# A change to a kernel

A Trainium2 kernel in raw Bass. Each change is traced through the code before it is run; then its result is given, and at the end why.

## The inputs

The reference program's inputs, by name, type and shape:

~~~text
x: float32 [6250, 256]
src: int32 [106250]
dst: int32 [106250]
L0_gnn_W1: float32 [256, 256]
L0_gnn_b1: float32 [256]
L0_gnn_W2: float32 [256, 256]
L0_gnn_b2: float32 [256]
L0_mix_W_qkv: float32 [256, 384]
L0_mix_W_out: float32 [128, 256]
L0_mix_b_out: float32 [256]
L0_ffn_W1: float32 [256, 1024]
L0_ffn_b1: float32 [1024]
L0_ffn_Wg: float32 [1024, 8]
L0_ffn_bg: float32 [8]
L0_ffn_Wd: float32 [8, 1024, 256]
L0_ffn_bd: float32 [8, 256]
L1_gnn_W_self: float32 [256, 256]
L1_gnn_W_neigh: float32 [256, 256]
L1_gnn_b: float32 [256]
L1_mix_w_qkv: float32 [256, 768]
L1_mix_b_qkv: float32 [768]
L1_mix_norm_g: float32 [256]
L1_mix_norm_b: float32 [256]
L1_mix_w_fc1: float32 [256, 768]
L1_mix_b_fc1: float32 [768]
L1_mix_w_fc2: float32 [768, 256]
L1_mix_b_fc2: float32 [256]
L1_ffn_sW1: float32 [256, 256]
L1_ffn_sb1: float32 [256]
L1_ffn_sW2: float32 [256, 128]
L1_ffn_sb2: float32 [128]
L1_ffn_sW3: float32 [128, 256]
L1_ffn_sb3: float32 [256]
L1_ffn_eW1: float32 [4, 256, 128]
L1_ffn_eb1: float32 [4, 128]
L1_ffn_eW2: float32 [4, 128, 64]
L1_ffn_eb2: float32 [4, 64]
L1_ffn_eW3: float32 [4, 64, 256]
L1_ffn_eb3: float32 [4, 256]
L1_ffn_gW: float32 [256, 4]
L1_ffn_gb: float32 [4]
~~~

## The kernel

This version passes the check below. Parts that the changes do not touch are left out, as marked.

~~~python
import itertools
from contextlib import ExitStack
import concourse.bass as bass
from concourse import mybir
F32 = mybir.dt.float32
BF16 = mybir.dt.bfloat16
I32 = mybir.dt.int32
ALU = mybir.AluOpType
ACT = mybir.ActivationFunctionType
AX = mybir.AxisListType
P = 128
N = 6250
D = 256
E = 106250
T = -(-N // P)
# ... lines 16 to 20 left out
RING = 16
# ... lines 22 to 24 left out
NE = 8
HC = HID // P
REG = (T + 1) * P
JUNK = NE * REG
ZERO = JUNK + P
# ... lines 30 to 35 left out
    def __init__(self, eng, sem, per=0):
        self.eng, self.sem, self.per, self.base, self.k = eng, sem, per, 0, 0
# ... lines 38 to 45 left out
class Step:
    def __init__(self, sem, depth=2):
        self.sem, self.depth = sem, depth
    def after(self, t):
        return self.sem, t + 1 + self.depth
    def room(self, t):
        return self.sem, t + 1
# ... lines 53 to 66 left out
def build(nc, A, out):
    with ExitStack() as ctx:
# ... lines 69 to 71 left out
        def sem(name, keep=False):
            s = nc.alloc_semaphore(name=name)
            if not keep:
                stage_sems.append(s)
            return s
# ... lines 77 to 82 left out
        XN = sb("XN", [P, T * D])
        AR = sb("AR", [P, T * D + T * (D + 1)])
        ACC = AR[:, 0:T * D]
# ... lines 86 to 90 left out
        work = sb("work", [P, 2048])
# ... lines 92 to 97 left out
        ident = sb("ident", [P, P])
# ... lines 99 to 105 left out
        dinv = sb("dinv", [P, T])
# ... lines 107 to 113 left out
        ps = [ctx.enter_context(nc.psum_tensor(f"ps{b}", [P, 512], F32)) for b in range(8)]
# ... lines 115 to 138 left out
        def stats_of(v, x, s_chain):
            def part(t, b):
                v.bn_stats(mv[:, bass.ds(t, 1), :].rearrange("p t c -> p (t c)"), x[:, bass.ds(t * D, D)]).then_inc(s_chain, 1)
# ... lines 142 to 190 left out
        g0 = wreg[:, 1024:1536].rearrange("p (c n) -> p c n", c=2)
# ... lines 192 to 200 left out
        LG = [0, 4, 12, 24, 36, T]
        KG = [0, 12, 24, 36, 44, T - 1]
        XC = [(q, min(q + 4, T)) for q in range(0, T, 4)]
        XA = 4
# ... lines 205 to 219 left out
        def steps(prefix, names):
            return [Step(sem(prefix + n)) for n in names.split()]
        def col(t):
            return bass.ds(t * D, D)
        def to_table(sp, n, h, s_tab):
            with sp.Fori(0, T) as i:
                sp.wait_ge(*h.after(i))
                sp.dma_start(table[n][bass.ds(i * P, P), :], ACC[:, bass.ds(i * D, D)]).then_inc(s_tab, 16)
            sp.wait_ge(s_tab, T * 16)
        with nc.Block() as block:
            s_x = [sem(f"x_in{q}") for q in range(5)]
            s_es, s_ed, s_sp, s_dp, s_cst, s_iota = (sem(n) for n in ("src_in", "dst_in", "src_pad", "dst_pad", "consts", "iotas"))
            s_oh, s_hs, s_pf, s_ci, s_cn, s_lb, s_sh = (sem(n) for n in "one_hot hist prefix chunk counted lower shifted".split())
            s_cg = [sem(f"chunk_row{b}") for b in range(CG)]
            s_vr = [sem(f"visit_rows{k}") for k in range(VC)]
            s_ds, s_tot, s_cv, s_vf, s_vt = (sem(n) for n in ("ds", "tot", "cv", "vf", "vt"))
            s_key, s_srt = sem("sort_key"), sem("sorted")
            s_at, s_ad, s_v0, s_lnf, s_ve, s_sl = (sem(n) for n in ("at", "ad", "v0", "lnf", "ve", "sl"))
            s_ln, s_tp, s_xt, s_mm, s_kc, s_hc = (sem("a_" + n) for n in "ln tp xt mm kc hc".split())
            s_w, s_wc, s_sa, s_sd, s_tab = (sem("a_" + n) for n in "w wc scaled_a scaled_v tab".split())
            s_km, s_p, s_sub, s_ex, s_dv = (sem("c_" + n) for n in "km p sub ex dinv".split())
            @block.sync
            def _(sp):
# ... lines 243 to 251 left out
                def x_group(q):
                    t0, t1 = LG[q], min(LG[q + 1], T - 1)
                    sp.dma_start(xv[:, t0:t1, :], A["x"][t0 * P:t1 * P, :].rearrange("(t p) d -> p t d", p=P)).then_inc(s_x[q], 16)
# ... lines 255 to 271 left out
                def to_table0(t):
# ... lines 273 to 276 left out
                    sp.dma_start(table[0][t * P:(t + 1) * P, :], ACC[:, t * D:(t + 1) * D]).then_inc(s_tab, 16)
# ... lines 278 to 290 left out
            def _(g):
                g.memset(e_i[:, 1, KC - 1, :], PAD_DST).then_inc(s_cst, 1)
                g.memset(e_i[:, 0, KC - 1, :], 0).then_inc(s_cst, 1)
                g.memset(XN[:, (T - 1) * D:T * D], 0.0).then_inc(s_cst, 1)
# ... lines 295 to 302 left out
                g.memset(ident[:, :], 0.0).then_inc(s_cst, 1)
# ... lines 304 to 316 left out
                for t in range(T):
                    if t >= CG:
                        g.wait_ge(s_cn, t - CG + 1)
                    g.indirect_dma_start(out=cgat[t % CG], out_offset=None, in_=dst_pad,
                                         in_offset=bass.IndirectOffsetOnAxis(ap=cidx[:, t:t + 1].bitcast(I32), axis=0)).then_inc(s_cg[t % CG], 16)
# ... lines 322 to 329 left out
            def _(a):
# ... lines 331 to 334 left out
                def h_copy(t):
                    a.wait_ge(s_kc, t + 1)
                    a.copy(ACC[:, t * D:(t + 1) * D], ps[5 + t % 3][:, 0:D]).then_inc(s_hc, 1)
                def scale(ts):
                    for t in ts:
# ... lines 340 to 342 left out
                        a.activation(h, h, ACT.Copy, scale=dinv[:, t:t + 1]).then_inc(s_sa, 1)
# ... lines 344 to 347 left out
                for t in range(T + 3):
                    if t + 3 < T:
                        ln(t + 3)
                    if t < T:
# ... lines 352 to 354 left out
                        a.copy(xT[t % 3], ps[t % 2][:, 0:D]).then_inc(s_xt, 1)
# ... lines 356 to 360 left out
                for j in range(XA):
                    t0, t1 = XC[j]
                    a.wait_ge(s_sub, j + 1)
                    a.activation(Kt[:, t0:t1, :], Kt[:, t0:t1, :], ACT.Exp).then_inc(s_ex, 1)
            @block.tensor
            def _(pe):
# ... lines 367 to 375 left out
                def search(t):
# ... lines 377 to 383 left out
                    if t == 43:
                        pe.wait_ge(s_key, 1)
                        for q, rep in enumerate((key, cnt0, first0, iota[:, 0:T])):
                            pe.transpose(ps[3][0:T, q * P:(q + 1) * P], rep, ident[:, :]).then_inc(s_srt, 1)
# ... lines 388 to 411 left out
                for c in range(2):
                    ins = pe.transpose(ps[3][:, c * P:(c + 1) * P], wq[:, c, :], ident[:, :])
# ... lines 414 to 416 left out
                pe.transpose(ps[1][:, 0:P], kmax, ident[:, :]).then_inc(s_p, 1)
                pe.wait_ge(s_km, 2)
                pe.matmul(ps[1][:, P:2 * P], nmat, ident[:, :], start=True, stop=True).then_inc(s_p, 1)
                def visit_list(k):
# ... lines 421 to 423 left out
                    for a in range(2):
                        pe.transpose(ps[(0, 2)[k % 2]][:, a * P:a * P + P], vst[:, (2 * (k % 2) + a) * P:(2 * (k % 2) + a + 1) * P],
                                     ident[:, :]).then_inc(s_vt, 1)
                pe.wait_ge(s_hc, T)
                for k in range(VC):
                    if 1 <= k <= XA:
                        pe.wait_ge(s_ex, k)
                        for t in range(*XC[k - 1]):
# ... lines 432 to 434 left out
            def _(v):
# ... lines 436 to 463 left out
                def stats(t):
                    if t in LG:
                        v.wait_ge(s_x[LG.index(t)], 32 if t == LG[4] else 16)
                    v.bn_stats(mv[:, t, :], XN[:, t * D:(t + 1) * D]).then_inc(s_sl, 1)
# ... lines 468 to 480 left out
                def search(t):
# ... lines 482 to 523 left out
                    if t == 43:
                        t49 = gsml[:, T:2 * T]
                        link(v.tensor_scalar(t49, deg[:, :], 1.0, None, ALU.add))
                        rsqrt(v, link, t49, dinv[:, :], gsml[:, 0:T], T)
# ... lines 528 to 551 left out
                for t in range(T + 2):
# ... lines 553 to 557 left out
                    for g, t0, t1 in ((2, 2, 8), (3, 12, 18), (4, 23, 30)):
                        if t0 <= t < t1:
                            for u in range(LG[g] + 2 * (t - t0), min(LG[g] + 2 * (t - t0) + 2, LG[g + 1])):
                                stats(u)
                        if t == t1:
# ... lines 563 to 576 left out
                for t0, t1 in XC[0:XA + 1]:
                    v.tensor_tensor(Kt[:, t0:t1, :], Kt[:, t0:t1, :], kmax.unsqueeze(1).broadcast_to([P, t1 - t0, P]), ALU.add).then_inc(s_sub, 1)
# ... lines 579 to 586 left out
                for k in range(VC):
                    for t in left[3 * k:3 * k + 3]:
                        h = ACC[:, t * D:(t + 1) * D]
                        v.tensor_scalar(h, h, dinv[:, t:t + 1], None, ALU.mult).then_inc(s_sd, 1)
# ... lines 591 to 593 left out
                    at = 2 * (k % 2) * P
                    v.tensor_copy(vst[:, at:at + P], e_i[:, 0, k, :]).then_inc(s_vf, 1)
                    v.tensor_scalar(vst[:, at + P:at + 2 * P], e_i[:, 1, k, :], tv[:, k:k + 1], None, ALU.add).then_inc(s_vf, 1)
# ... lines 597 to 603 left out
        def turns(first, last, side, visit):
            for i in range(first, last):
                x0, x1 = bound(i), bound(i + 1)
                for q in range(max(x1 - x0, QN)):
                    if q < QN:
                        side(i, q)
                    if x0 + q < x1:
                        visit(x0 + q)
                side(i, QN)
# ... lines 613 to 623 stand in the diff
            if LAG <= i <= 2 * LAG - 2:
# ... lines 625 to 643 stand in the diff
            @block.sync
            def _(sp):
                load_bias(sp, b_row, A["L0_gnn_b1"], s_bias)
                load_bias(sp, b_row2, A["L0_mix_b_out"], s_bias)
                def x_tile(s):
                    if s == T - 1:
                        sp.dma_start(xr[s % 3][0:LAST], A["x"][(T - 1) * P:N, :]).then_inc(s_x[s % 3], 16)
                    else:
                        t = loads(mybir.EngineType.SP, slot[0:1, s:s + 1], T - 2)[0]
                        sp.dma_start(xr[s % 3], A["x"][bass.ds(t * P, P), :]).then_inc(s_x[s % 3], 16)
                x_tile(0)
                x_tile(1)
                for s in range(T):
                    if s + 2 < T:
                        if s > 0:
                            sp.wait_ge(*bw.after(s - 1))
                        x_tile(s + 2)
                    sp.wait_ge(*bh.after(s))
                    t = loads(mybir.EngineType.SP, slot[0:1, s:s + 1], T - 1)[0]
                    sp.dma_start(table[1][bass.ds(t * P, P), :], ACC[:, bass.ds(t * D, D)]).then_inc(s_tab, 16)
                sp.wait_ge(s_tab, T * 16)
            @block.gpsimd
# ... lines 666 to 673 stand in the diff
            def _(a):
# ... lines 675 to 681 stand in the diff
                    ins.then_inc(s_abs, 1)
                    a.wait_ge(s_abs, Q + 1)
                    a.activation(hot[Q % 4], hot[Q % 4], ACT.Relu, scale=-1.0, bias=one[:, :]).then_inc(s_hot, 1)
                def visit(x):
                    if x % 4 == 3 and x // 4 + 3 < VIS // 4:
                        one_hot(x // 4 + 3)
                def side(i, q):
                    s, j = i - 1, XA + i
                    if q == 1 and j < len(XC):
                        if i > 0:
                            a.wait_ge(s_ks, i)
                        a.activation(Kt[:, XC[j][0]:XC[j][1], :], Kt[:, XC[j][0]:XC[j][1], :], ACT.Exp).then_inc(s_ke, 1)
# ... lines 694 to 711 stand in the diff
                def visit(x):
# ... lines 713 to 725 stand in the diff
                        pe.wait_ge(s_kv, 1)
                        for c in range(2):
                            ins = pe.transpose(ps[4][:, c * P:(c + 1) * P], pxn[:, c * P:(c + 1) * P], ident[:, :])
                    if n == 1:
                        pe.wait_ge(s_kv, 2)
                        for c in range(2):
                            ins = pe.matmul(ps[6][:, 0:P], wv[:, c, :], pxT[:, c, :], start=c == 0, stop=c == 1)
                    if n == 2:
                        pe.wait_ge(s_kv, 3)
                        ins = pe.matmul(ps[4][:, 0:D], cT, wout, start=True, stop=True)
                    if n == 3:
                        pe.wait_ge(s_kv, 4)
                        for c in range(2):
                            ins = pe.matmul(ps[6][:, c * D:(c + 1) * D], wqT[:, c * P:(c + 1) * P], m1, start=True, stop=True)
# ... lines 740 to 776 stand in the diff
                held = {}
# ... lines 778 to 786 stand in the diff
                            v.tensor_tensor(acc, acc, pair(y), ALU.add).then_inc(s_av, 1)
                def tile_of(t):
                    return loads(mybir.EngineType.DVE, slot[0:1, t:t + 1], T - 1)[0]
                link = Chain(v, s_kl)
                def fold(n):
                    v.wait_ge(s_kp, n + 1)
                    if n == 0:
                        link(v.reciprocal(nmax, ps[6][:, 0:1]))
                        link(v.tensor_scalar(pxn, ps[4][:, 0:D], nmax, 32.0 ** -0.5, ALU.mult, ALU.mult))
# ... lines 796 to 801 left out
                    if n == 3:
                        link(v.tensor_copy(m1, ps[4][:, 0:D]))
                    if n == 4:
                        link(v.tensor_copy(wreg[:, 1024:1536], ps[6][:, :]))
                    v.sem_inc(s_kv, 1)
                def side(i, q):
                    s = i - 1
                    if q == 10 and XA + i + 1 < len(XC):
                        t0, t1 = XC[XA + i + 1]
# ... lines 811 to 824 stand in the diff
                        v.scalar_tensor_tensor(b_x1, b_z, 0.0, XN[:, bass.ds(held["s"] * D, D)], ALU.max, ALU.add).then_inc(bx1.sem, 1)
                    if q == 6 and has(s):
                        v.wait_ge(*bx1.after(s))
                        v.wait_ge(s_x[s % 3], 16 * (s // 3 + 1))
                        if s >= 16:
                            v.wait_ge(*r.after(s - 16))
                        v.tensor_tensor(x1_of(s), b_x1, xr[s % 3], ALU.add).then_inc(bw.sem, 1)
                    for m in mix_steps(i, q, 4):
                        v.wait_ge(*bw.after(m))
                        v.tensor_tensor(x1_of(m), x1_of(m), b_row2, ALU.add).then_inc(rb.sem, 1)
                    for m in mix_steps(i, q, 5):
# ... lines 836 to 847 stand in the diff
        bgr, i8 = wreg[:, 3136:3144], wreg[:, 3144:3152]
        ltri = wreg[:, 3152:3152 + P]
        ones = wreg[:, 3280:3280 + P]
        valid, junk_row = wreg[:, 3408:3408 + T], wreg[:, 3457:3457 + T]
        cnt = wreg[:, 3506:3514]
        pcol = wreg[:, 3514:3515]
        HR0 = 20736
        hr = [AR[:, HR0 + b * HID:HR0 + (b + 1) * HID] for b in range(3)]
        hT = AR[:, HR0 + 3 * HID:HR0 + 4 * HID]
        bdtab = AR[:, HR0:HR0 + NE * D]
        XW0 = 16384
        XW = [AR[:, XW0 + b * HC * D:XW0 + (b + 1) * HC * D] for b in range(2)]
        XH, XHT = AR[:, 12544:12544 + HID], AR[:, 13568:13568 + HID]
        xy = AR[:, 14592:14592 + D]
        xbd = [AR[:, 14848 + b * D:14848 + (b + 1) * D] for b in range(2)]
        xoff, xexp = work[0:1, 1840:1840 + NB1].bitcast(I32), work[0:1, 1880:1880 + NB1].bitcast(I32)
        dq, av8, xkey, xsel = (work[:, 1920 + 8 * q:1928 + 8 * q] for q in range(4))
        avm, xkm = (work[:, 1952 + q:1953 + q] for q in range(2))
        xall = work[:, 1960:1960 + BLK]
# ... lines 867 to 869 left out
        def wd_of(e):
            return AR[:, e * HC * D:(e + 1) * HC * D] if e < WDN else XW[e - WDN]
        def has_block(k):
            return 0 <= k < NB1
        f_row, f_xT, zbuf = work[:, 0:D], work[:, D:2 * D], work[:, 1536:1536 + D]
        hot = [mring[:, :], work[:, 512:1024], work[:, 1024:1536]]
        banks = [0, 1, 2, 5]
        l8, key8, sel8, rnk8 = (work[:, 1792 + 8 * q:1800 + 8 * q] for q in range(4))
        m1x, km, posv = (work[:, 1824 + q:1825 + q] for q in range(3))
# ... lines 879 to 905 left out
        s_gr = [sem(f"f_g{u}") for u in range(RING // 2)]
        s_mv, s_av, s_abs, s_hot = (sem("f_" + n) for n in "visit added abs hot".split())
        srow, ftp, fxt, ffm, fhb, fgl, ft8, fht, flg, fsl, fpf, fps = (
            Step(sem("f_" + n), 1) for n in "srow tp xt mm hb gl t8 ht lg sl pf pos".split())
        s_w, s_k, s_kc, s_ns, s_sl, s_ps = (sem("f_" + n) for n in "w k kc norm route place".split())
# ... lines 911 to 913 left out
        xt8, xcp, xmm, xyb = (Step(sem("x_" + n), 1) for n in "t8 cp mm yb".split())
        s_pk, s_xh, s_xy, s_ti, s_zr, s_z = (sem("x_" + n) for n in "pick rows y_out tail_i zero_row zeros".split())
        s_xw = [sem(f"x_wd{b}") for b in range(2)]
        s_tz = sem("x_tail_zero")
        with nc.Block() as block:
            @block.sync
            def _(sp):
# ... lines 921 to 930 left out
                for i in range(T + 4):
                    k = i - 12
                    if has_block(k):
                        sp.wait_ge(s_pk, NPICK * (k + 1))
                        at = sp.value_load(xoff[0:1, k:k + 1], min_val=0, max_val=JUNK - P)
# ... lines 936 to 939 left out
                        sp.dma_start(XH, h_sorted[bass.ds(at, P), :]).then_inc(s_xh, 16)
                        sp.wait_ge(xmm.sem, k)
                        sp.dma_start(XW[k % 2].rearrange("p (k n) -> p k n", n=D),
                                     A["L0_ffn_Wd"][bass.ds(e, 1)].rearrange("e (k p) n -> p (e k) n", p=P)).then_inc(s_xw[k % 2], 16)
                        sp.wait_ge(xyb.sem, k)
                        sp.dma_start(xbd[k % 2], A["L0_ffn_bd"][bass.ds(e, 1)].rearrange("e n -> (e n)").partition_broadcast(P)
# ... lines 946 to 963 left out
            def _(g):
# ... lines 965 to 975 left out
                def visit(x):
                    u = x % RING
                    if x >= RING and x % 2 == 0:
                        g.wait_ge(s_mv, (x + 2 - RING) // 2)
                    g.indirect_dma_start(out=rows[:, u * D:(u + 1) * D], out_offset=None, in_=table[1],
                                         in_offset=bass.IndirectOffsetOnAxis(ap=src_idx[:, x:x + 1], axis=0)).then_inc(s_gr[u // 2], 16)
                def side(i, q):
                    f = i - 6
                    if q == 6 and has(f):
                        g.wait_ge(*fps.after(f))
                        g.wait_ge(*fgl.after(f))
                        g.indirect_dma_start(out=h_sorted, out_offset=bass.IndirectOffsetOnAxis(ap=idx_stage[:, f % 3:f % 3 + 1], axis=0),
                                             in_=hr[f % 3], in_offset=None).then_inc(s_sc[f % 3], 16)
                    if q == 17 and i == T:
                        g.wait_ge(s_mv, VIS // 2)
                        g.memset(zrow, 0.0).then_inc(s_zr, 1)
                turns(0, T + 6, side, visit)
                g.wait_ge(s_ti, 1)
                g.wait_ge(s_zr, 1)
                for e in range(NE):
                    g.indirect_dma_start(out=h_sorted, out_offset=bass.IndirectOffsetOnAxis(ap=tail_i[:, e:e + 1], axis=0),
# ... lines 997 to 1001 left out
            def _(a):
                start(a, fgl, fht)
                def one_hot(Q):
                    if Q >= 3:
                        a.wait_ge(s_mv, 2 * Q - 4)
                    for k in range(4):
                        ins = a.activation(hot[Q % 3][:, k * P:(k + 1) * P], iota[:, :], ACT.Abs, scale=-1.0,
                                           bias=dst_rel[:, 4 * Q + k:4 * Q + k + 1])
                    ins.then_inc(s_abs, 1)
                    a.wait_ge(s_abs, Q + 1)
                    a.activation(hot[Q % 3], hot[Q % 3], ACT.Relu, scale=-1.0, bias=one[:, :]).then_inc(s_hot, 1)
                def visit(x):
                    if x % 4 == 3 and x // 4 + 2 < VIS // 4:
                        one_hot(x // 4 + 2)
                def side(i, q):
                    f, k = i - 3, i - 13
                    if q == 11 and has_block(k):
                        a.wait_ge(*xt8.after(k))
                        a.wait_ge(*xmm.room(k))
                        a.copy(XHT[:, 0:512], ps[3][:, :])
                        a.copy(XHT[:, 512:1024], ps[4][:, :]).then_inc(xcp.sem, 1)
# ... lines 1023 to 1025 left out
                    if q == 16 and has(f):
                        a.wait_ge(*ft8.after(f))
                        a.wait_ge(*flg.room(f))
                        a.copy(hT[:, 0:512], ps[3][:, :])
                        a.copy(hT[:, 512:1024], ps[4][:, :]).then_inc(fht.sem, 1)
# ... lines 1031 to 1033 left out
                turns(0, T + 5, side, visit)
            @block.tensor
            def _(pe):
                start(pe, ftp, ffm, ft8, flg, fpf, xt8, xmm)
                pe.wait_ge(s_k, 8)
                def visit(x):
                    Q = x // 4
                    if x % 4 == 0:
                        pe.wait_ge(s_hot, Q + 1)
                    if x % 2 == 0:
                        if x >= 2 * len(banks):
                            pe.wait_ge(s_av, x + 2 - 2 * len(banks))
                        pe.wait_ge(s_gr[x % RING // 2], x // RING * 32 + 32)
                    ins = pe.matmul(pair(x), hot[Q % 3][:, x % 4 * P:(x % 4 + 1) * P],
                                    rows[:, x % RING * D:(x % RING + 1) * D], start=True, stop=True)
                    if x % 2 == 1:
                        ins.then_inc(s_mv, 1)
                def side(i, q):
                    s, f, b = i - 2, i - 3, i - 13
                    if q in (9, 10) and has_block(b):
# ... lines 1054 to 1059 left out
                        for k in range(4 * (q - 9), 4 * (q - 8)):
                            ins = pe.transpose(ps[3 + k // 4][:, k % 4 * P:(k % 4 + 1) * P], XH[:, k * P:(k + 1) * P], ident[:, :])
# ... lines 1062 to 1093 left out
                    if q == 8 and has(s):
# ... lines 1095 to 1097 left out
                        pe.transpose(ps[7][:, D + P:2 * D], f_row[:, P:D], ident[:, :]).then_inc(ftp.sem, 1)
# ... lines 1099 to 1113 left out
            def _(v):
                start(v, srow, fxt, fhb, fsl, fps, xyb)
                link = Chain(v, s_kc)
                held = {}
# ... lines 1118 to 1125 left out
                def visit(x):
                    if x % RING == 0:
                        held["cols"] = loads(mybir.EngineType.DVE, acc_at[0:1, x:x + RING], (T - 1) * D)
                    if x % 2 == 1:
                        v.wait_ge(s_mv, x // 2 + 1)
                        for y in (x - 1, x):
                            acc = ACC[:, bass.ds(held["cols"][y % RING], D)]
                            if y > 0:
                                v.wait_ge(s_av, y)
                            v.tensor_tensor(acc, acc, pair(y), ALU.add).then_inc(s_av, 1)
                def tile_of(t):
                    return loads(mybir.EngineType.DVE, slot[0:1, t:t + 1], T - 1)[0]
                def residual(s, k):
                    if k > 0 or s > 0:
                        v.wait_ge(s_ns, NS * s + k)
                    if k == 0:
# ... lines 1142 to 1144 left out
                        v.wait_ge(s_av, bound(s + 1) if s < T - 1 else VIS)
                        v.scalar_tensor_tensor(zbuf, ACC[:, bass.ds(t * D, D)], dinv[:, bass.ds(t, 1)], b_row, ALU.mult,
                                               ALU.add).then_inc(s_ns, 1)
                    elif k == 1:
                        v.scalar_tensor_tensor(held["x"], zbuf, 0.0, held["x"], ALU.max, ALU.add).then_inc(s_ns, 1)
                    elif k < NORM + 2:
                        norm(v, k - 2, held["x"], n_stats, n_w).then_inc(s_ns, 1)
                    else:
                        v.wait_ge(*ftp.room(s))
                        v.tensor_scalar(f_row, held["x"], n_w[:, 0:1], n_w[:, 3:4], ALU.subtract, ALU.mult).then_inc(s_ns, 1)
# ... lines 1155 to 1176 left out
                def place(f, k):
# ... lines 1178 to 1190 left out
                    if k == 4:
                        v.tensor_copy(pos_all[:, bass.ds(tile_of(f), 1)], idx_stage[:, f % 3:f % 3 + 1]).then_inc(s_ps, 1)
# ... lines 1193 to 1213 left out
                def side(i, q):
# ... lines 1215 to 1262 left out
        with nc.Block() as block:
            s_v, s_a, s_bp, s_bt, s_bd = (sem("e_" + n) for n in "v a bp table bd".split())
            mxg, sm = gsml[:, 0:T], gsml[:, T:2 * T]
            c1, c2, ex, y = steps("e_", "c1 c2 ex y")
            t8 = Step(sem("e_t8"), 4)
# ... lines 1268 to 1270 left out
            def _(sp):
                load_bias(sp, bdtab, A["L0_ffn_bd"].rearrange("e n -> (e n)"), s_bd)
                sp.wait_ge(s_bt, 1)
                for t in range(NB2 + 3):
                    if t < NB2:
                        at = sp.value_load(hoff[0:1, t:t + 1], min_val=0, max_val=ZERO)
                        sp.wait_ge(*t8.room(t))
                        sp.dma_start(hL[t % 4], h_sorted[bass.ds(at, P), :]).then_inc(s_hl[t % 4], 16)
# ... lines 1279 to 1285 left out
            def _(a):
# ... lines 1287 to 1289 left out
                for t in range(NB2):
# ... lines 1291 to 1293 left out
                    a.copy(bT[b][:, 512:1024], ps[2 * b + 1][:, :]).then_inc(c2.sem, 1)
            @block.tensor
            def _(pe):
                start(pe, t8, ex)
                pe.wait_ge(s_bp, 1)
                for q in range(3):
                    pe.transpose(ps[7][0:1, q * P:(q + 1) * P], bcol[4 + q], ident[:, :]).then_inc(s_bp, 1)
# ... lines 1301 to 1303 left out
                def p_ex(t):
                    at = pe.value_load(eoff[0:1, t:t + 1], min_val=0, max_val=XW0 + HC * D)
# ... lines 1306 to 1323 left out
            def _(v):
# ... lines 1325 to 1376 left out
                def v_y(t):
                    at = v.value_load(doff[0:1, t:t + 1], min_val=0, max_val=(NE - 1) * D)
# ... lines 1379 to 1381 left out
                    v.tensor_tensor(yb[t % 2], ps[4 + t % 2][:, 0:D], bdtab[:, bass.ds(at, D)], ALU.add).then_inc(y.sem, 1)
# ... lines 1383 to 1428 left out
        with nc.Block() as block:
            xt, mm, tb = steps("h_", "xt mm tb")
            row, gr, tp = (Step(sem("h_" + n), 4) for n in "row gr tp".split())
            ya = Step(sem("h_ya"), YG)
            s_yg = [sem(f"h_yg{b}") for b in range(YG)]
            s_w, s_sl, s_n, s_nf, s_one, s_tab, s_bs, s_k = (sem("h_" + n) for n in "w sl n nf one tab bs k".split())
# ... lines 1435 to 1465 left out
            def _(g):
# ... lines 1467 to 1472 left out
                for t in range(T):
                    g.wait_ge(*ya.room(t))
                    g.indirect_dma_start(out=yg[t % YG], out_offset=None, in_=y_sorted,
                                         in_offset=bass.IndirectOffsetOnAxis(ap=pos_all[:, t:t + 1], axis=0)).then_inc(s_yg[t % YG], 16)
# ... lines 1477 to 1487 left out
            def _(a):
                start(a, row, tb)
                def a_tb(t):
                    a.wait_ge(*mm.after(t))
                    a.copy(ACC[:, t * D:(t + 1) * D], ps[2 + t % 2][:, 0:D]).then_inc(tb.sem, 1)
                for t in range(T):
                    a.wait_ge(s_nf, t // HG + 1)
                    a.wait_ge(*gr.room(t))
                    a.activation(x3[t % 4][:, 0:D], XN[:, t * D:(t + 1) * D], ACT.Identity, bias=nmr[:, t:t + 1],
                                 scale=rstd[:, t:t + 1]).then_inc(row.sem, 1)
# ... lines 1498 to 1570 left out
        t1 = ACC[:, 2048:2560].rearrange("p (c n) -> p c n", c=2)
# ... lines 1572 to 1687 left out
        s_mv, s_av, s_abs, s_hota, s_hotv = (sem("j_" + n) for n in "visit added abs hot_a hot_v".split())
        row, tp, xt, gm, w2s, mh, tn, hx, f1, f2, o = (Step(sem("j_" + n), 1) for n in "row tp xt gm w2 mh tn hx f1 f2 o".split())
        s_gl = sem("j_gl")
        srow, ftp, fxt, gt, lg, e1, pr, e2, l1a, l1, r1, l2, wg, wt, wtc, bw, mu, r2, l3, ad = (
# ... lines 1692 to 1699 left out
        with nc.Block() as block:
# ... lines 1701 to 1717 left out
            def _(a):
# ... lines 1719 to 1728 left out
                def mix_row(t):
                    at = loads(mybir.EngineType.Activation, slot[0:1, t:t + 1], T - 1)[0]
# ... lines 1731 to 1733 left out
                def side(i, q):
# ... lines 1735 to 1782 left out
                def visit(x):
# ... lines 1784 to 1789 left out
            def _(pe):
                start(pe, tp, gm, tn, f1, f2, ftp, gt, l1a, l1, l2, wt, bw, l3)
                def visit(x):
                    u, Q = x % RING, x // 4
# ... lines 1794 to 1814 left out
                def side(i, q):
# ... lines 1816 to 1890 left out
            def _(v):
# ... lines 1892 to 1894 left out
                held = {}
# ... lines 1896 to 1900 left out
                def visit(x):
# ... lines 1902 to 1986 left out
                def side(i, q):
# ... lines 1988 to 2052 left out
~~~

## The check

Each version is built for the chip and then run in the instruction-level simulator with its race detector on. The run must end, and the outputs must be finite and agree with the reference within bounds. A version can fail by a data race, a semaphore race, a deadlock, NaN or inf, wrong values, a read of memory that it has not written, or a refusal by the build. The simulator fills memory that was never written with NaN and refuses most reads of bytes that still belong to an earlier tile. The race detector takes semaphore waits and drains, with what follows from them, as order. Queue order serves between TensorE's matmuls and transposes, except in the row-tile case below; on another engine it does not order a compute instruction's write after an earlier compute instruction's read, whatever the distance. It also counts as data races, when nothing orders them, two engines on one PSUM bank and 32-partition quadrant, reads included; two matmuls from different row tiles of one tiling mode into one bank and quadrant; and two Pool instructions in which different Q7 cores both read or both write the same 16 partitions, the cores being counted from each operand's start partition. A wait on an engine's compute instruction covers its earlier compute instructions. Most reads of SBUF or PSUM bytes last written under another tensor's name are refused, padding included.

## Change 1, to the kernel above

~~~diff
--- before.py
+++ after.py
@@ -613,11 +613,11 @@
         def has(t):
             return 0 <= t < T
         b_row, b_row2 = bias_rows[:, 0:D], bias_rows[:, D:2 * D]
-        LAG = 11
-        MSLOTS = ((0, 2, 4, 6, 7, 8), (9, 11, 13, 15, 16, 17))
+        LAG = 12
+        MSLOTS = (((0, 0), (0, 11), (0, 12), (1, 3), (1, 2), (1, 4)), ((0, 4), (0, 15), (0, 16), (1, 8), (1, 7), (1, 9)))
         xr = [free(4096 + b * D, D) for b in range(3)]
-        FOLD_DVE = [(9, 1), (9, 6), (9, 11), (9, 16), (10, 4)]
-        FOLD_PE = [(9, 4), (9, 9), (9, 14), (10, 2)]
+        FOLD_DVE = [(9, 1), (9, 13), (10, 8), (11, 3), (11, 16)]
+        FOLD_PE = [(9, 12), (10, 7), (11, 2), (11, 14)]
         def x1_of(t):
             return free(t % 16 * D, D)
         def mixed(i):
@@ -625,19 +625,21 @@
                 return [2 * (i - LAG), 2 * (i - LAG) + 1]
             return [i - 1] if 2 * LAG - 1 <= i <= T else []
         def mix_steps(i, q, k):
-            return [m for n, m in enumerate(mixed(i)) if MSLOTS[n][k] == q]
-        r_row, r_xT = work[:, 0:D], work[:, 2 * D:3 * D]
+            return [m for d in (0, 1) for n, m in enumerate(mixed(i - d)) if MSLOTS[n][k] == (d, q)]
+        r_row = [work[:, 0:D], AR[:, T * D:T * D + D]]
+        r_xT = [work[:, 2 * D:3 * D], AR[:, T * D + D:T * D + 2 * D]]
+        r_ps = [ps[4], ps[6]]
         b_z = gates[:, 512:768]
         b_x1, b_xT = work[:, D:2 * D], work[:, 3 * D:4 * D]
         hot = [mring[:, :], gates[:, 0:4 * P], work[:, 1024:1536], work[:, 1536:2048]]
         s_gr = [sem(f"b_g{u}") for u in range(RING // 2)]
         s_mv, s_av, s_abs, s_hot = (sem("b_" + n) for n in "visit added abs hot".split())
-        row, tp, xt, gm, rb, r, bz, bx1, bw, btp, bxt, bmm, bh = (
-            Step(sem("b_" + n), 1) for n in "row tp xt gm rb r z x1 w btp bxt mm h".split())
+        row, tp, xt, gm, rb, r = (Step(sem("b_" + n), 2) for n in "row tp xt gm rb r".split())
+        bz, bx1, bw, btp, bxt, bmm, bh = (Step(sem("b_" + n), 1) for n in "z x1 w btp bxt mm h".split())
         s_bias, s_tab = sem("b_bias"), sem("b_tab")
         s_x = [sem(f"b_xin{b}") for b in range(3)]
         s_ke, s_ks, s_kp, s_kv, s_kl = (sem("b_k" + n) for n in "e s p v l".split())
-        banks = [0, 1, 2, 3, 5]
+        banks = [0, 1, 2, 3]
         def pair(x):
             return ps[banks[x // 2 % len(banks)]][:, x % 2 * D:(x % 2 + 1) * D]
         with nc.Block() as block:
@@ -666,8 +668,8 @@
             def _(g):
                 for x in range(VIS):
                     u = x % RING
-                    if x >= RING and x % 2 == 0:
-                        g.wait_ge(s_mv, (x + 2 - RING) // 2)
+                    if x >= RING and x % 4 == 0:
+                        g.wait_ge(s_mv, (x + 4 - RING) // 4)
                     g.indirect_dma_start(out=rows[:, u * D:(u + 1) * D], out_offset=None, in_=table[0],
                                          in_offset=bass.IndirectOffsetOnAxis(ap=src_idx[:, x:x + 1], axis=0)).then_inc(s_gr[u // 2], 16)
             @block.scalar
@@ -675,7 +677,7 @@
                 start(a, row, xt, bxt)
                 def one_hot(Q):
                     if Q >= 4:
-                        a.wait_ge(s_mv, 2 * Q - 6)
+                        a.wait_ge(s_mv, Q - 3)
                     for k in range(4):
                         ins = a.activation(hot[Q % 4][:, k * P:(k + 1) * P], iota[:, :], ACT.Abs, scale=-1.0,
                                            bias=dst_rel[:, 4 * Q + k:4 * Q + k + 1])
@@ -694,18 +696,18 @@
                     for m in mix_steps(i, q, 0):
                         t = loads(mybir.EngineType.Activation, slot[0:1, m:m + 1], T - 1)[0]
                         a.wait_ge(*tp.room(m))
-                        a.copy(r_row, XN[:, bass.ds(t * D, D)]).then_inc(row.sem, 1)
+                        a.copy(r_row[m % 2], XN[:, bass.ds(t * D, D)]).then_inc(row.sem, 1)
                     for m in mix_steps(i, q, 2):
                         a.wait_ge(*tp.after(m))
                         a.wait_ge(*gm.room(m))
-                        a.copy(r_xT, ps[4][:, 0:D]).then_inc(xt.sem, 1)
-                    if q == 9 and has(s):
+                        a.copy(r_xT[m % 2], r_ps[m % 2][:, 0:D]).then_inc(xt.sem, 1)
+                    if q == 14 and has(s):
                         a.wait_ge(*btp.after(s))
                         a.wait_ge(*bmm.room(s))
                         a.copy(b_xT, ps[7][:, 0:D]).then_inc(bxt.sem, 1)
                 for Q in range(3):
                     one_hot(Q)
-                turns(0, T + 1, side, visit)
+                turns(0, T + 2, side, visit)
             @block.tensor
             def _(pe):
                 start(pe, tp, gm, btp, bmm)
@@ -713,13 +715,13 @@
                     Q = x // 4
                     if x % 4 == 0:
                         pe.wait_ge(s_hot, Q + 1)
+                        if x >= 2 * len(banks):
+                            pe.wait_ge(s_av, x + 4 - 2 * len(banks))
                     if x % 2 == 0:
-                        if x >= 2 * len(banks):
-                            pe.wait_ge(s_av, x + 2 - 2 * len(banks))
                         pe.wait_ge(s_gr[x % RING // 2], x // RING * 32 + 32)
                     ins = pe.matmul(pair(x), hot[Q % 4][:, x % 4 * P:(x % 4 + 1) * P], rows[:, x % RING * D:(x % RING + 1) * D],
                                     start=True, stop=True)
-                    if x % 2 == 1:
+                    if x % 4 == 3:
                         ins.then_inc(s_mv, 1)
                 def fold(n):
                     if n == 0:
@@ -740,37 +742,38 @@
                     ins.then_inc(s_kp, 1)
                 def side(i, q):
                     s, j = i - 1, XA + i
-                    if q in (6, 12) and j < len(XC):
+                    if q in (11, 16) and j < len(XC):
                         pe.wait_ge(s_ke, i + 1)
                         t0, t1 = XC[j]
-                        for t in range(t0 if q == 6 else t0 + 2, min(t1, t0 + 2) if q == 6 else t1):
+                        for t in range(t0 if q == 11 else t0 + 2, min(t1, t0 + 2) if q == 11 else t1):
                             ins = context(pe, t)
                             if t == T - 1:
                                 ins.then_inc(s_kp, 1)
                     if (i, q) in FOLD_PE:
                         fold(FOLD_PE.index((i, q)))
                     for m in mix_steps(i, q, 1):
+                        pe.wait_ge(s_kv, 5)
                         pe.wait_ge(*row.after(m))
                         pe.wait_ge(*r.room(m))
-                        pe.transpose(ps[4][:, 0:P], r_row[:, 0:P], ident[:, :])
-                        pe.transpose(ps[4][:, P:D], r_row[:, P:D], ident[:, :]).then_inc(tp.sem, 1)
-                    if q == 5 and has(s):
+                        pe.transpose(r_ps[m % 2][:, 0:P], r_row[m % 2][:, 0:P], ident[:, :])
+                        pe.transpose(r_ps[m % 2][:, P:D], r_row[m % 2][:, P:D], ident[:, :]).then_inc(tp.sem, 1)
+                    if q == 13 and has(s):
                         pe.wait_ge(*bx1.after(s))
                         pe.wait_ge(*bh.room(s))
                         pe.transpose(ps[7][:, 0:P], b_x1[:, 0:P], ident[:, :])
                         pe.transpose(ps[7][:, P:D], b_x1[:, P:D], ident[:, :]).then_inc(btp.sem, 1)
                     for m in mix_steps(i, q, 3):
                         pe.wait_ge(*xt.after(m))
-                        pe.wait_ge(s_kv, 5)
                         for c in range(2):
-                            ins = pe.matmul(ps[4][:, D:2 * D], r_xT[:, c * P:(c + 1) * P], g0[:, c, :], start=c == 0, stop=c == 1)
+                            ins = pe.matmul(r_ps[m % 2][:, D:2 * D], r_xT[m % 2][:, c * P:(c + 1) * P], g0[:, c, :],
+                                            start=c == 0, stop=c == 1)
                         ins.then_inc(gm.sem, 1)
-                    if q == 13 and has(s):
-                        pe.wait_ge(*bxt.after(s))
+                    if q == 5 and has(s - 1):
+                        pe.wait_ge(*bxt.after(s - 1))
                         for c in range(2):
                             ins = pe.matmul(ps[7][:, D:2 * D], b_xT[:, c * P:(c + 1) * P], w2[:, c, :], start=c == 0, stop=c == 1)
                         ins.then_inc(bmm.sem, 1)
-                turns(0, T + 1, side, visit)
+                turns(0, T + 2, side, visit)
             @block.vector
             def _(v):
                 start(v, rb, r, bz, bx1, bw, bh)
@@ -778,9 +781,9 @@
                 def visit(x):
                     if x % RING == 0:
                         held["cols"] = loads(mybir.EngineType.DVE, acc_at[0:1, x:x + RING], (T - 1) * D)
-                    if x % 2 == 1:
-                        v.wait_ge(s_mv, x // 2 + 1)
-                        for y in (x - 1, x):
+                    if x % 4 == 3:
+                        v.wait_ge(s_mv, x // 4 + 1)
+                        for y in range(x - 3, x + 1):
                             acc = ACC[:, bass.ds(held["cols"][y % RING], D)]
                             if y > 0:
                                 v.wait_ge(s_av, y)
@@ -811,14 +814,16 @@
                         v.tensor_tensor(Kt[:, t0:t1, :], Kt[:, t0:t1, :], kmax.unsqueeze(1).broadcast_to([P, t1 - t0, P]), ALU.add).then_inc(s_ks, 1)
                     if (i, q) in FOLD_DVE:
                         fold(FOLD_DVE.index((i, q)))
-                    if q == 1 and has(s):
+                    if q == 1:
+                        held["before"] = held.get("s")
+                    if q == 4 and has(s):
                         held["s"] = tile_of(s)
                         v.wait_ge(s_bias, 2 * 16)
                         v.wait_ge(s_av, bound(s + 1) if s < T - 1 else VIS)
                         v.wait_ge(*bx1.after(s - 1))
                         v.scalar_tensor_tensor(b_z, ACC[:, bass.ds(held["s"] * D, D)], dinv[:, bass.ds(held["s"], 1)], b_row, ALU.mult,
                                                ALU.add).then_inc(bz.sem, 1)
-                    if q == 2 and has(s):
+                    if q == 5 and has(s):
                         v.wait_ge(*bz.after(s))
                         v.wait_ge(*btp.room(s))
                         v.wait_ge(*bw.room(s))
@@ -836,12 +841,12 @@
                         at = XN[:, bass.ds(tile_of(m) * D, D)]
                         v.wait_ge(*gm.after(m))
                         v.wait_ge(*rb.after(m))
-                        v.tensor_tensor(at, x1_of(m), ps[4][:, D:2 * D], ALU.add).then_inc(r.sem, 1)
-                    if q == 17 and has(s):
-                        v.wait_ge(*bmm.after(s))
-                        v.tensor_scalar(ACC[:, bass.ds(held["s"] * D, D)], ps[7][:, D:2 * D], dinv[:, bass.ds(held["s"], 1)], None,
+                        v.tensor_tensor(at, x1_of(m), r_ps[m % 2][:, D:2 * D], ALU.add).then_inc(r.sem, 1)
+                    if q == 6 and has(s - 1):
+                        v.wait_ge(*bmm.after(s - 1))
+                        v.tensor_scalar(ACC[:, bass.ds(held["before"] * D, D)], ps[7][:, D:2 * D], dinv[:, bass.ds(held["before"], 1)], None,
                                         ALU.mult).then_inc(bh.sem, 1)
-                turns(0, T + 1, side, visit)
+                turns(0, T + 2, side, visit)
         ff1 = wreg[:, 0:2048].rearrange("p (c n) -> p c n", c=2)
         b1row = wreg[:, 2048:2048 + HID]
         wg = wreg[:, 3072:3072 + HC * NE].rearrange("p (k n) -> p k n", n=NE)
~~~

### Trace

1. Hunks in order.
   - Constants: `LAG` 11→12, `MSLOTS` becomes (d, q) pairs, and `FOLD_DVE`/`FOLD_PE` move.
   - Buffers and steps: `r_row`, `r_xT` and `r_ps` are doubled (`AR[:, T*D:T*D+2*D]`, `ps[6]`). `row..r` get depth 2, and `banks` drops ps[5].
   - Pool: gather wait per four visits.
   - ACT: one-hot wait `Q - 3`, mix copies indexed by `m % 2`, `bxt` at q 14, and `T + 2` turns.
   - PE: `s_av` wait and `s_mv` increment per four, context at q 11/16, `s_kv` wait moved earlier, `btp` at q 13, and `bmm` in the next turn at q 5.
   - DVE: adds in fours, `held["before"]`, z at q 4, x1 at q 5, and bh in the next turn at q 6.

2. Visit banks. PE at x=8 waits `s_av` ≥ 8+4-8 = 4, so visits 0..3 have been added. Visits 8..11 use banks 0 and 1, last held by 0..3. At x=12 it waits for 8, and banks 2 and 3 held 4..7. DVE reads after `s_mv` ≥ x//4+1, which is incremented on the last matmul of the four, and TensorE matmuls complete in program order. Neither side is in the other's two banks.

3. Rows ring. Gather x=16 waits `s_mv` ≥ 1 (visits 0..3), and slots 0..3 are refilled by x=16..19. At x=20 it waits for 2. PE waits `s_gr` at every even x for both DMAs (32 per round). Does round 1 increment before round 0's wait is met? No, because the refill needs matmuls issued after that wait.

4. One-hot ring. Q=4 waits `s_mv` ≥ 1, so group 0 has finished with `hot[0]`. The call comes from ACT visit x=7 (Q=x//4+3=4), and PE does group 0 without needing it. That is no cycle.

5. Partial groups. z for s at turn s+1 waits `s_av` ≥ bound(s+1) = x0. The group that holds x0-1 ends at x0+2 at latest, whose DVE visit is at q 2. At q 4 those adds are issued, provided the segment has three visits. `bound` and VIS are left out. E/128 over 49 tiles is about 17 a tile, and VIS is consumed in RING loads and `VIS // 4` one-hots, which points to multiples of 16. For s = T-1 the old code waited for VIS at q 1, so all but at most one visit lies before turn T.

6. Mix order. `Step.room(t)` is sem ≥ t+1. The depth increments presumably come from `start`, whose body is left out; depth-4 steps use the same calls. Turn 12 gives m=0,1 and turn 22 gives 20,21. Turn 23 has 2*LAG-1 = 23, so m=22, and turn 49 gives 48. Its d=1 parts run at turn 50, which `turns(0, T + 2, ...)` includes. Each step kind keeps rising m: row at q 0/4, tp 11/15, xt 12/16, gm next 3/8, rb next 2/7, r next 4/9. Counts therefore match indices.

7. Mix buffers. row(m) waits tp(m-2) before overwriting `r_row[m%2]`. xt(m) waits gm(m-2) before overwriting `r_xT`. tp(m) waits r(m-2), whose chain includes the ACT read of that bank by xt(m-2). gm waits xt(m), so ACT has left the bank, and DVE reads after gm(m). Even and odd m are in different banks, 4 and 6. Does tp(2) at (13,11) wait for something later? r(0) is at (13,4). tp(3) at (13,15) needs r(1) at (13,9).

8. ps[6] against the fold. DVE fold 4 copies ps[6] into `wreg`, including g0. The PE transpose now has `pe.wait_ge(s_kv, 5)` before it, and the later g0 read follows on the same queue. s_kv is raised after `link`; the body of `Chain` is left out, and that path is unchanged.

9. Fold order. Context of tile 48 comes at turn 8 (XC[12]=(48,49)) at q 11, and q 16 has an empty range. The sequence is DVE (9,1), PE (9,12), DVE (9,13), PE (10,7), DVE (10,8), PE (11,2), DVE (11,3), PE (11,14), DVE (11,16). Each waits on an earlier slot, and tp(0) comes at (12,11). Exp at q 1 needs the subtraction of the previous turn's q 10, and context at q 11 follows.

10. b chain. In turn s+1, x1 at q 5 waits btp(s-1) from (s,13). btp(s) at q 13 waits x1(s) at q 5 and bh(s-1) at q 6. bxt(s) at q 14 waits bmm(s-1) from q 5. bmm(s) is at (s+2,5) and bh(s) at (s+2,6). The order is acyclic. ps[7]: bmm waits for the ACT read, and btp waits for the DVE read through bh.

11. `held["before"]`. At turn 2, q 1 it takes tile_of(0), then q 4 replaces `held["s"]`, and q 6 writes tile 0. At turn 50, q 1 keeps tile_of(48) while q 4 is skipped. Could a later load overwrite that register? `loads` is left out. Values already outlive other tile loads in the old code (q 1 to 17), and one more live value is small.

12. SP. x_tile(s+2) follows bh(s-1) at turn s+1, and bw(s+2) comes at turn s+3. Nothing is circular. bh(48) at turn 50 releases the last store.

13. x1 ring of 16. bw(16) at (17,6) waits r(0), issued at (13,4), and bw(37) at (38,6) needs r(21) from (23,9). r(m) writes XN after rb(m), which followed bw(m) and x1(m), so the earlier XN read is covered. The ACT row read is covered through tp, xt and gm. For m=48, rb at (50,2) follows bw at (49,6).

14. New bytes `AR[:, 12544:13056]`. Who else holds them? Placement of `Kt` and `free` is left out. If `Kt` (6272 columns) starts there, these are its tiles 0..3, whose exp and context ran in the preceding Block; the tail of 12593 leaves 6321 for `free`, of which `x1_of` and `xr` need 4864. The sizes fit that layout. row(1) has no wait on `s_kv`, so operands of the fold living there could be exposed, but no printed line shows any. ACT writes each half before PE reads it, under the name AR.

15. Forecast. No printed chain fails. The riskiest access is the ps[6] transpose for m=1, closed by `pe.wait_ge(s_kv, 5)` and later by `r.room(m)`. The remaining doubt is the unprinted owner of the AR bytes and the segment bounds. A pass is expected.

Verdict before the run: it passes the check (chance of passing: 82 in 100).

### Result

The version passed the check. It also gave the right result on a Trainium2 chip.

## Why change 1 passed

A near version deadlocked:

~~~text
DeadlockException: Deadlock detected!
simulate(): machine quiescent with 5 timeline(s) still parked — deadlock:
  Core 0: DVE waits for an instruction of its own.
  The program has branches, so an instruction said to be still to come may never run.
  Core 0: DVE is stuck at I-11760 (EventSemaphore, just before kernel.py:819): b_added (Sem111) is 36 and must be >= 37. DVE I-11780 (TensorTensor, kernel.py:787) would add 1, but comes 8 instructions after this wait, on the same engine; 843 more instructions would add to it.
[cut]
~~~

From that version to this one (the hunks that bear on the fault; 10 others are left out):

~~~diff
--- before.py
+++ after.py
@@ -812,5 +815,7 @@
                     if (i, q) in FOLD_DVE:
                         fold(FOLD_DVE.index((i, q)))
-                    if q == 1 and has(s):
+                    if q == 1:
+                        held["before"] = held.get("s")
+                    if q == 4 and has(s):
                         held["s"] = tile_of(s)
                         v.wait_ge(s_bias, 2 * 16)
~~~

The easiest place to break is the DVE wait `v.wait_ge(s_av, bound(s + 1) if s < T - 1 else VIS)`. It waits for adds that the same engine issues in its own stream. In turn s+1, `turns` runs `side(i, q)` before `visit(x0 + q)`, and `bound(s + 1)` is x0.

The old kernel added in pairs at odd x. Visit x0-1 was therefore added at x0 at latest, in q 0, and z at `q == 1` was safe. The change adds only at `x % 4 == 3`, so the group holding x0-1 can end as late as x0+2, whose visit is at q 2.

The near version had the adds in fours but kept z at `if q == 1 and has(s)`. Its message fits: b_added is 36 and must be 37. So x0 is likely 37, and visit 36 is added only with visit 39. DVE had issued visits through 37, and the missing TensorTensor stands 8 instructions behind the wait on the same engine.

The line that prevents this is `if q == 4 and has(s)`, by which the visits through x0+3 have been passed where the segment is that long. The x1 step at `q == 5` follows it, and bh moves to the next turn with `held["before"]`. The rule comes from the code's program order and from the message.

The trace in hindsight. The forecast was right. Step 5 decided it: "the group that holds x0-1 ends at x0+2 at latest, whose DVE visit is at q 2", before z at q 4. The near run likely shows exactly that worst case, with x0 = 37 and the group ending at 39. Step 15 ranked the ps[6] transpose as riskiest and left the segment bounds as a doubt.

Left-out lines or guesses carried step 5 (`bound`, `VIS`), step 6 (`start`), step 8 (`Chain`), step 11 (`loads`) and step 14 (owners of the AR bytes). The pass settles these for the check's input, and the correct chip run agrees. Neither shows that a segment of one or two visits would be safe; that is not run.

To carry over. When work on an in-order engine is grouped into larger batches, recompute for each wait on that batch's semaphore in the same stream the latest slot at which the needed batch is issued. Check group boundaries that do not match segment boundaries, here x0 = 37 with groups of four.
